# A change to a kernel

A Trainium2 kernel in raw Bass. Each change is traced through the code before it is run; then its result is given, and at the end why.

## The inputs

From the reference program:

~~~python
kernel_name = 'mk_xattn_ffn_d1_seqx_r4_f8a158'
~~~

The reference program's inputs, by name, type and shape:

~~~text
x: float32 [16, 112, 512]
ctx_2048: float32 [16, 375, 512]
mask_BxS2_bk0: bool [16, 375]
L0_ffn_gate_weight: float32 [64, 512]
L0_ffn_gate_up_proj: float32 [64, 384, 512]
L0_ffn_down_proj: float32 [64, 512, 192]
L0_ffn_similarity: float32 [64, 64]
~~~

## The kernel

This version passes the check below. Parts that the changes do not touch are left out, as marked.

~~~python
from contextlib import ExitStack
import concourse.bass as bass
from concourse import mybir
ALU = mybir.AluOpType
ACT = mybir.ActivationFunctionType
AX = mybir.AxisListType.X
F32 = mybir.dt.float32
F32R = mybir.dt.float32r
BF16 = mybir.dt.bfloat16
I32 = mybir.dt.int32
U32 = mybir.dt.uint32
U8 = mybir.dt.uint8
P = 128
B, T, D = 16, 112, 512
M, MC = 375, 125
MK = M // MC
DK = D // P
E, TOPK, SELK = 64, 8, 4
THRESH = 0.5
F = 192
FR = F - P
TOK = B * T
LIST = TOK
UNIT = 256
OVER = 128
PAD_LIST = E * LIST
ROWS = TOK + UNIT
ROW = D + E
PCOLS = 5
NSENT = TOPK - SELK
MAX_OVER = 128
EPS = 1e-5
SCALE = float(D) ** -0.5
NEG = 1e30
LOW_KEY = -87.33
class At:
    def __init__(self, g, off, kind=None):
        self.g, self.off, self.kind = g, off, kind
        self.par = off % 2
        self.turn = g + off // 2 if not isinstance(g, int) or g else off // 2
        self.n = g * 2 + off if not isinstance(g, int) or g else off
    def __sub__(self, lag):
        return At(self.g, self.off - lag, self.kind)
def program(nc, x, ctx, ctxT, mask, gwT, w1, w2a, w2b, sim, out):
    table = nc.dram_tensor("list_table", (PAD_LIST + UNIT, 1), I32, kind="Internal").ap()
    normed = nc.dram_tensor("normed_tokens", (ROWS, ROW), F32, kind="Internal").ap()
    plan_d = nc.dram_tensor("plan_rows", (MAX_OVER, PCOLS), I32, kind="Internal").ap()
    with ExitStack() as stack:
        def sb(name, shape, dt=F32):
            return stack.enter_context(nc.sbuf_tensor(name, shape, dt))
        def two(name, shape, dt=F32):
            return [sb(f"{name}{i}", shape, dt) for i in range(2)]
        def rstd_tiles(name):
            return {k: sb(f"rstd_{name}_{k}", [T, 1]) for k in ("var", "log", "rough", "square", "half", "exact")}
        def sem(name):
            return stack.enter_context(nc.semaphore(name))
        def sem2(name):
            return [sem(f"{name}{i}") for i in range(2)]
        bank = [stack.enter_context(nc.psum_tensor(f"bank{i}", [P, 512], F32)) for i in range(8)]
        ident = sb("ident", [P, P])
        not_ident = sb("not_ident", [E, E])
        tri = sb("tri", [T, T], BF16)
        tri_incl = sb("tri_incl", [E, E], BF16)
        ident_b = sb("ident_b", [E, E], BF16)
        ones_b = sb("ones_b", [P, P], BF16)
        ones_f = sb("ones_f", [E, P])
        col_i = sb("col_i", [P, E], I32)
        col = sb("col", [P, E])
        list_base = sb("list_base", [P, E])
        thr_i = sb("thr_i", [P, E], I32)
        over_thr = sb("over_thr", [P, 12])
        pair_thr = sb("pair_thr", [P, E])
        row_i = sb("row_i", [P, 1], I32)
        row = sb("row", [P, 1])
        zeros = sb("zeros", [P, ROW])
        blank = sb("blank", [E, LIST // UNIT, UNIT], I32)
        sim_s = sb("sim_s", [E, E])
        gw_s = sb("gw_s", [P, DK, E])
# ... lines 79 to 104 left out
        run = two("run", [T, 2, E], BF16)
# ... lines 106 to 108 left out
        s8c = sb("s8c", [T, 1]); s8i = sb("s8i", [T, 1])
        wd = two("wd", [T, E])
        place = sb("place", [T, E]); placed = sb("placed", [T, E]); placed8 = sb("placed8", [T, TOPK])
        slot8 = two("slot8", [T, TOPK], I32)
        token = two("token", [T, 1], I32)
        prim = sb("prim", [E, E]); pen = sb("pen", [E, E]); simd = sb("simd", [E, E])
        sime = sb("sime", [E, E]); cand = sb("cand", [E, E]); candm = sb("candm", [E, E])
        best = sb("best", [E, 8]); bidx = sb("bidx", [E, 8], U32); bidxf = sb("bidxf", [E, 1])
        cp = sb("cp", [E, 1]); tot = sb("tot", [E, 1]); sec = sb("sec", [E, 1])
# ... lines 118 to 120 left out
        nover_b = sb("nover_b", [E, P], BF16); map_b = sb("map_b", [E, P], BF16)
        cum = sb("cum", [P, E]); le = sb("le", [P, E]); len_ = sb("len_", [P, E])
        eid = sb("eid", [P, 1]); pre = sb("pre", [P, 1])
        ohm = sb("ohm", [P, E]); ohs = sb("ohs", [P, E])
# ... lines 125 to 147 left out
        const_pool = sem("const_pool"); const_dve = sem("const_dve"); const_in = sem("const_in")
        filled = sem("filled")
        x_in = sem2("x_in"); xr_in = sem2("xr_in"); ctxT_in = sem2("ctxT_in"); ctx_in = sem2("ctx_in")
        mask_in = sem2("mask_in")
        x1_out = sem2("x1_out"); xn2_out = sem2("xn2_out")
        c_norm = sem("c_norm"); c_normed = sem("c_normed"); c_renorm = sem("c_renorm"); xn_s = sem("xn_s"); xn2_s = sem("xn2_s"); madd_s = sem("madd_s"); wd_out = sem2("wd_out"); wt_early_s = sem("wt_early_s"); wt_s = sem("wt_s"); c_score = sem("c_score"); c_resid = sem("c_resid")
        c_top = sem("c_top"); c_place = sem("c_place")
        xnT_ps = sem("xnT_ps"); score_ps = sem("score_ps"); pT_ps = sem("pT_ps"); read_ps = sem("read_ps")
        xn2T_ps = sem("xn2T_ps"); logit_ps = sem("logit_ps"); place_ps = sem("place_ps")
        xnT_sb = sem("xnT_sb"); probs_sb = sem("probs_sb"); pT_sb = sem("pT_sb"); xn2T_sb = sem("xn2T_sb")
        exps_sb = sem("exps_sb"); rough_a = sem("rough_a"); rough_c = sem("rough_c")
        tabled = sem2("tabled")
        plan_ps = sem("plan_ps"); c_plan = sem("c_plan"); plan_out = sem("plan_out"); plan_in = sem("plan_in")
# ... lines 161 to 165 left out
        xh_s = sem("xh_s"); xl_s = sem("xl_s"); silu_s = sem("silu_s"); h_s = sem("h_s")
        hh_s = sem("hh_s"); hl_s = sem("hl_s"); ys_s = sem("ys_s")
        cleared = sem("cleared"); spacer = sem("spacer")
        NORM, NORMED, SCORE, RESID, RENORM, TOP, PLACE = 3, 4, 2, 6, 4, 9, 11
        def split_wait(eng, s, value):
            wait(eng, s, value)
            if not isinstance(value, int):
                eng.sem_inc(spacer, 1)
        def wait(eng, s, value):
            if not isinstance(value, int) or value > 0:
                eng.wait_ge(s, value)
        class Chain:
            def __init__(self, eng, s, links, n):
                self.eng, self.s, self.links, self.base, self.c = eng, s, links, n * links, 0
            def link(self, ins, alone=False):
                self.c += 1
                ins.then_inc(self.s, 1)
                yield
                if self.c < self.links:
                    (split_wait if alone else wait)(self.eng, self.s, self.base + self.c)
            def done(self):
                assert self.c == self.links, (self.c, self.links)
        def taking_turns(slot, *stages):
            going = []
            batches(slot, *((lag, lambda b, stage=stage: going.append(stage(b))) for lag, stage in stages))
            while going:
                going = [chain for chain in going if next(chain, "ended") != "ended"]
        def phase1(eng, body):
            for n in range(-2, 6):
                body(At(0, n))
            with eng.Fori(3, 7) as g:
                for j in range(2):
                    body(At(g, j))
            for n in range(14, 21):
                body(At(0, n))
        def batches(slot, *stages):
            for lag, stage in stages:
                b = slot - lag
                if not isinstance(b.g, int) or 0 <= b.off < B:
                    stage(b)
        def phase2(eng, pairs, body):
            for n in range(-3, 4):
                body(At(0, n))
            with eng.Fori(2, 30) as g:
                for j in range(2):
                    body(At(g, j, "main"))
            for n in range(60, 68):
                body(At(0, n))
            with eng.Fori(34, pairs + 32) as g:
                for j in range(2):
                    body(At(g, j, "over"))
            for j in range(2):
                body(At(pairs + 32, j, "last"))
        def units(slot, *stages):
            for lag, stage in stages:
                u = slot - lag
                if slot.kind == "last" and u.off >= 0:
                    continue
                if slot.kind is None:
                    if u.off < 0:
                        continue
                    u.kind = "main" if u.off < E else "over"
                if u.kind == "last":
                    u.kind = "over"
                stage(u)
        def only(kind, stage):
            def do(u):
                if u.kind == kind:
                    stage(u)
            return do
        def tiles(u):
            return 2 if u.kind == "main" else 1
        def upto(u, back):
            if u.kind == "main" or (isinstance(u.g, int) and u.off - back < E):
                return (u.n - back + 1) * 2
            return u.n - back + 1 + E
        def before(u):
            return upto(u, 1)
        def before_par(u):
            return u.turn * 2 if u.kind == "main" else u.turn + E // 2
        def turned(u):
            return bank[2 + u.par][:, 0:2 * P].rearrange("p (k t) -> p k t", k=2)
        def pairs_of(eng):
            eng.wait_ge(plan_in, 16)
            return eng.value_load(prow[0:1, 3:4], min_val=3, max_val=59)
        block = stack.enter_context(nc.Block())
        @block.sync
        def _(sp):
            sp.dma_start(gw_s[:], gwT).then_inc(const_in, 16)
            sp.dma_start(sim_s[:], sim).then_inc(const_in, 16)
            def load_early(b):
                split_wait(sp, xn_s, b.n - 1)
                sp.dma_start(xa[b.par][:], x[bass.ds(b.n, 1)].rearrange("a t d -> (a t) d")).then_inc(x_in[b.par], 16)
                split_wait(sp, score_ps, b.n - 1)
                sp.dma_start(ctxT_s[b.par][:], ctxT[bass.ds(b.n, 1)].rearrange("a p c m -> (a p) c m")).then_inc(ctxT_in[b.par], 16)
                split_wait(sp, madd_s, b.n - 1)
                sp.dma_start(mask_s[b.par][:], mask[bass.ds(b.n, 1)].broadcast_to([T, M])).then_inc(mask_in[b.par], 16)
            def load_late(b):
                split_wait(sp, read_ps, b.n - 1)
                sp.dma_start(ctx_s[b.par][:], ctx[bass.ds(b.n, 1)].rearrange("a (c p) d -> (a p) c d", p=MC)).then_inc(ctx_in[b.par], 16)
                split_wait(sp, c_resid, (b.n - 1) * RESID)
                sp.dma_start(xr[b.par][:], x[bass.ds(b.n, 1)].rearrange("a t d -> (a t) d")).then_inc(xr_in[b.par], 16)
            def store(b):
                split_wait(sp, c_resid, b.n * RESID + 3)
                sp.dma_start(out[bass.ds(b.n * T, T), :], x1[b.par][:]).then_inc(x1_out[b.par], 16)
            def store_normed(b):
                split_wait(sp, xn2_s, b.n + 1)
                sp.dma_start(normed[bass.ds(b.n * T, T), 0:D], xn2[b.par][:]).then_inc(xn2_out[b.par], 16)
            def store_weights(b):
                split_wait(sp, c_place, b.n * PLACE + 6)
                sp.dma_start(normed[bass.ds(b.n * T, T), D:ROW], wd[b.par][:]).then_inc(wd_out[b.par], 16)
            def fill(b):
                sp.wait_ge(const_pool, 1)
                sp.dma_start(out[TOK:TOK + P, :], zeros[:, 0:D]).then_inc(filled, 16)
                sp.dma_start(out[TOK + P:ROWS, :], zeros[:, 0:D]).then_inc(filled, 16)
                sp.dma_start(normed[TOK:TOK + P, :], zeros[:]).then_inc(filled, 16)
                sp.dma_start(normed[TOK + P:ROWS, :], zeros[:]).then_inc(filled, 16)
                sp.wait_ge(const_pool, 2)
                sp.dma_start(table[0:PAD_LIST].rearrange("(e n) c -> e (n c)", e=E),
                             blank[:].rearrange("e a b -> e (a b)")).then_inc(filled, 16)
                sp.dma_start(table[PAD_LIST:PAD_LIST + UNIT].rearrange("(o n) c -> o (n c)", o=1),
                             blank[0:1, 0]).then_inc(filled, 16)
            def slot(s):
                batches(s, (-2, load_early), (-1, load_late))
                if isinstance(s.g, int) and s.off == -1:
                    fill(s)
                batches(s, (2, store_normed), (4, store_weights), (1, store))
            phase1(sp, slot)
            sp.wait_ge(c_plan, PLAN)
            sp.dma_start(plan_d, plani[:]).then_inc(plan_out, 16)
            sp.wait_ge(plan_out, 16)
            sp.dma_start(prow[:], plan_d.rearrange("(o r) c -> o (r c)", o=1)).then_inc(plan_in, 16)
            pairs = pairs_of(sp)
            for p in range(2):
                sp.wait_ge(tabled[p], B // 2 * TOPK * 16)
            def expert(u):
                if u.kind == "main":
                    return sp.value_load(prow[0:1, bass.ds(u.n * PCOLS + 2, 1)], min_val=0, max_val=E - 1)
                return sp.value_load(prow[0:1, bass.ds((u.n - E) * PCOLS, 1)], min_val=0, max_val=E - 1)
            def first_entry(u):
                if u.kind == "main":
                    return u.n * LIST
                return sp.value_load(prow[0:1, bass.ds((u.n - E) * PCOLS + 1, 1)], min_val=0, max_val=PAD_LIST)
            def load_list(u, dst, s):
                n = tiles(u)
                rows = table[bass.ds(first_entry(u), n * P), :].rearrange("(p t) c -> p (t c)", p=P)
                sp.dma_start(dst[u.par][:, 0:n], rows).then_inc(s[u.par], 16)
            def load_w1(u):
                split_wait(sp, w1h_s, u.n - 1)
                split_wait(sp, w1l_s, u.n - 1)
                sp.dma_start(raw1[u.par][:], w1[bass.ds(expert(u), 1)].rearrange("a p f -> (a p) f")).then_inc(w1_in[u.par], 16)
            def load_w2(u):
                split_wait(sp, w2h_s, u.n - 1)
                split_wait(sp, w2l_s, u.n - 1)
                e = expert(u)
                sp.dma_start(raw2[u.par][:, 0, :], w2a[bass.ds(e, 1)].rearrange("a p f -> (a p) f")).then_inc(w2_in[u.par], 16)
                sp.dma_start(raw2[u.par][0:FR, 1, :], w2b[bass.ds(e, 1)].rearrange("a p f -> (a p) f")).then_inc(w2_in[u.par], 16)
            def load_for_gather(u):
                split_wait(sp, gathered[u.par], before_par(u) * 16)
                split_wait(sp, held_s, u.n - 1)
                load_list(u, lg, lg_in)
            def slot2(s):
                units(s, (-3, load_for_gather), (-2, load_w1), (-1, load_w2))
            phase2(sp, pairs, slot2)
            n = pairs * 2 + E
            split_wait(sp, scattered, (pairs * 2 + 2 * E) * 16)
# ... lines 332 to 339 left out
        def _(pool):
            nc.gpsimd.memset(zeros[:], 0.0).then_inc(const_pool, 1)
            nc.gpsimd.iota(blank[:], [[0, LIST // UNIT], [1, UNIT]], base=TOK,
                           channel_multiplier=0).then_inc(const_pool, 1)
            nc.gpsimd.memset(ident[:], 0.0).then_inc(cleared, 1)
            nc.gpsimd.memset(tri[:], 1.0).then_inc(cleared, 1)
            nc.gpsimd.memset(tri_incl[:], 1.0).then_inc(cleared, 1)
            nc.gpsimd.memset(ident_b[:], 0.0).then_inc(cleared, 1)
            pool.wait_ge(cleared, 4)
            nc.gpsimd.affine_select(out=ident[:], in_=ident[:], compare_op=ALU.not_equal, fill=1.0, base=0,
                                    pattern=[[-1, P]], channel_multiplier=1).then_inc(const_pool, 1)
            nc.gpsimd.affine_select(out=tri[:], in_=tri[:], compare_op=ALU.is_gt, fill=0.0, base=0,
                                    pattern=[[1, T]], channel_multiplier=-1).then_inc(const_pool, 1)
            nc.gpsimd.affine_select(out=tri_incl[:], in_=tri_incl[:], compare_op=ALU.is_ge, fill=0.0, base=0,
                                    pattern=[[1, E]], channel_multiplier=-1).then_inc(const_pool, 1)
            nc.gpsimd.affine_select(out=ident_b[:], in_=ident_b[:], compare_op=ALU.not_equal, fill=1.0, base=0,
                                    pattern=[[-1, E]], channel_multiplier=1).then_inc(const_pool, 1)
            nc.gpsimd.memset(ones_b[:], 1.0).then_inc(const_pool, 1)
            nc.gpsimd.memset(ones_f[:], 1.0).then_inc(const_pool, 1)
            nc.gpsimd.iota(col_i[:], [[1, E]], base=0, channel_multiplier=0).then_inc(const_pool, 1)
            nc.gpsimd.iota(row_i[:], [[0, 1]], base=0, channel_multiplier=1).then_inc(const_pool, 1)
            for p in range(2):
                nc.gpsimd.iota(token[p][:], [[0, 1]], base=T * (p - 2), channel_multiplier=1).then_inc(const_pool, 1)
                for i in range(NSENT):
                    nc.gpsimd.memset(key[p][:, E + i:E + i + 1], float(i + 1)).then_inc(const_pool, 1)
            for i in range(NSENT):
                nc.gpsimd.memset(key4[:, SELK + i:SELK + i + 1], float(i + 1)).then_inc(const_pool, 1)
            nc.gpsimd.memset(planf[:], 0.0).then_inc(const_pool, 1)
            nc.gpsimd.memset(run[0][:], 0.0).then_inc(const_pool, 1)
            nc.gpsimd.memset(sg[:], 0.0).then_inc(const_pool, 1)
            pool.wait_ge(filled, 6 * 16)
            def enter(b):
                split_wait(pool, c_place, (b.n + 1) * PLACE)
                for k in range(TOPK):
                    pool.indirect_dma_start(table, bass.IndirectOffsetOnAxis(ap=slot8[b.par][:, k:k + 1], axis=0),
                                            token[b.par][:], None).then_inc(tabled[b.par], 16)
            phase1(pool, lambda s: batches(s, (4, enter)))
            pairs = pairs_of(pool)
            for p in range(2):
                pool.wait_ge(xn2_out[p], B // 2 * 16)
                pool.wait_ge(wd_out[p], B // 2 * 16)
                pool.wait_ge(x1_out[p], B // 2 * 16)
            def gather(u):
                split_wait(pool, lg_in[u.par], (u.turn + 1) * 16)
                split_wait(pool, xT_ps, upto(u, 2))
                split_wait(pool, wt_early_s, upto(u, 2))
                split_wait(pool, passed_s, u.n - 1)
                n = tiles(u)
                nc.gpsimd.tensor_copy(lists[0][u.par][:, 0:n], lg[u.par][:, 0:n]).then_inc(held_s, 1)
# ... lines 389 to 402 left out
            def hand_list(u):
                split_wait(pool, held_s, u.n + 1)
                split_wait(pool, taken_s, u.n - 1)
                n = tiles(u)
                nc.gpsimd.tensor_copy(lists[1][u.par][:, 0:n], lists[0][u.par][:, 0:n]).then_inc(passed_s, 1)
            def take_list(u):
                split_wait(pool, passed_s, u.n + 1)
                split_wait(pool, scattered, upto(u, 2) * 16)
                n = tiles(u)
                nc.gpsimd.tensor_copy(ls[u.par][:, 0:n], lists[1][u.par][:, 0:n]).then_inc(taken_s, 1)
            def scatter(u):
                split_wait(pool, taken_s, u.n + 1)
                split_wait(pool, ys_s, before(u) + tiles(u))
                split_wait(pool, scattered, before(u) * 16)
                for t in range(tiles(u)):
                    pool.indirect_dma_start(out, bass.IndirectOffsetOnAxis(ap=ls[u.par][:, t:t + 1], axis=0),
                                            ys[u.par][:, t, :], None, compute_op=ALU.add).then_inc(scattered, 16)
            phase2(pool, pairs, lambda s: units(s, (2, take_list), (0, hand_list), (0, weights_early), (-2, gather), (2, scatter)))
        @block.vector
        def _(dve):
            v = nc.vector
            dve.wait_ge(const_pool, CONSTS)
            v.tensor_copy(col[:], col_i[:]).then_inc(const_dve, 1)
            v.tensor_copy(row[:], row_i[:]).then_inc(const_dve, 1)
            v.tensor_scalar(not_ident[:], ident[0:E, 0:E], -1.0, 1.0, ALU.mult, ALU.add).then_inc(const_dve, 1)
            dve.wait_ge(const_dve, 3)
            v.tensor_scalar(list_base[:], col[:], -float(LIST), float(PAD_LIST), ALU.mult, ALU.add).then_inc(const_dve, 1)
            v.tensor_scalar(over_thr[:], col[:, 0:12], float(OVER), float(UNIT), ALU.mult, ALU.add).then_inc(const_dve, 1)
            v.tensor_scalar(pair_thr[:], col[:], 2.0, 6.0, ALU.mult, ALU.add).then_inc(const_dve, 1)
            dve.wait_ge(const_dve, 6)
            def norm(b):
                ch = Chain(dve, c_norm, NORM, b.n)
                dve.wait_ge(x_in[b.par], (b.turn + 1) * 16)
                wait(dve, xn_s, b.n)
                yield from ch.link(v.bn_stats(st_a[:], xa[b.par][:]), alone=True)
                yield from ch.link(v.bn_aggr(mv_a[:], st_a[:]))
                yield from ch.link(v.tensor_scalar(rstd_a["var"][:], mv_a[:, 1:2], EPS, None, ALU.add))
                ch.done()
            def newton(ch, r):
                yield from ch.link(v.tensor_tensor(r["square"][:], r["rough"][:], r["rough"][:], ALU.mult))
                yield from ch.link(v.tensor_scalar(r["half"][:], r["square"][:], r["var"][:], -0.5, ALU.mult, ALU.mult))
                yield from ch.link(v.scalar_tensor_tensor(r["exact"][:], r["half"][:], 1.5, r["rough"][:], ALU.add, ALU.mult))
            def normed_x(b):
                ch = Chain(dve, c_normed, NORMED, b.n)
                dve.wait_ge(rough_a, (b.n + 1) * 2)
                yield from newton(ch, rstd_a)
                yield from ch.link(v.tensor_scalar(shift_a[:], mv_a[:, 0:1], -1.0, rstd_a["exact"][:], ALU.mult, ALU.mult))
                ch.done()
            def norm_and_scale(b):
                yield from norm(b)
                yield from normed_x(b)
# ... lines 454 to 501 left out
            def place_entries(b):
# ... lines 503 to 508 left out
                yield from ch.link(v.reciprocal(s8i[:], s8c[:]))
                wait(dve, wd_out[b.par], b.turn * 16)
                yield from ch.link(v.tensor_scalar(wd[b.par][:], pm[:], s8i[:], None, ALU.mult))
                dve.wait_ge(place_ps, b.n + 1)
                yield from ch.link(v.tensor_tensor(place[:], list_base[0:T, :], bank[6][0:T, 0:E], ALU.subtract))
                yield from ch.link(v.tensor_tensor(placed[:], place[:], mk[b.par][:, 1, :], ALU.mult), alone=True)
                yield from ch.link(v.max(placed8[:], placed[:]))
                wait(dve, tabled[b.par], b.turn * TOPK * 16)
                yield from ch.link(v.tensor_scalar(slot8[b.par][:], placed8[:], -1.0, float(PAD_LIST), ALU.mult, ALU.add))
                yield from ch.link(v.tensor_scalar(token[b.par][:], token[b.par][:], 2 * T, None, ALU.add))
                ch.done()
            def slot(s):
                taking_turns(s, (4, place_entries), (3, top), (-1, norm_and_scale), (2, renormed_x))
                taking_turns(s, (0, score))
                taking_turns(s, (1, resid))
            phase1(dve, slot)
            ch = Chain(dve, c_plan, PLAN, 0)
            def step(ins):
                for _ in ch.link(ins):
                    pass
            dve.wait_ge(const_in, 32)
            dve.wait_ge(plan_ps, 1)
            step(v.tensor_scalar(prim[:], bank[7][0:E, 0:E], 0.0, None, ALU.is_gt))
            step(v.tensor_copy(cp[:], bank[7][0:E, 64:65]))
            step(v.tensor_copy(tot[:], bank[7][0:E, 80:81]))
            step(v.tensor_tensor(simd[:], sim_s[:], not_ident[:], ALU.mult))
            step(v.tensor_tensor(sime[:], simd[:], ident[0:E, 0:E], ALU.add))
            step(v.tensor_tensor(candm[:], sime[:], prim[:], ALU.mult))
# ... lines 537 to 549 left out
            step(v.tensor_scalar(map_b[:], ones_f[:], mapping[:], None, ALU.mult))
            assert ch.c == PLAN_A
            dve.wait_ge(plan_ps, 2)
            step(v.tensor_scalar(le[:], bank[7][:, 128:192], row[:], None, ALU.is_le))
            step(v.tensor_reduce(eid[:], le[:], AX, ALU.add))
            step(v.tensor_tensor(len_[:], bank[7][:, 192:256], le[:], ALU.mult))
            step(v.tensor_reduce(pre[:], len_[:], AX, ALU.add))
            step(v.tensor_scalar(ohs[:], col[:], eid[:], None, ALU.is_equal))
            step(v.tensor_tensor(ohm[:], bank[7][:, 256:320], ohs[:], ALU.mult))
            step(v.tensor_reduce(planf[:, 0:1], ohm[:], AX, ALU.add))
            step(v.tensor_tensor(rel[:], row[:], pre[:], ALU.subtract))
            step(v.tensor_scalar(relv[:], rel[:], float(OVER), float(UNIT), ALU.mult, ALU.add))
            step(v.tensor_scalar(real[:], eid[:], float(E), relv[:], ALU.is_lt, ALU.mult))
            step(v.scalar_tensor_tensor(planf[:, 1:2], eid[:], float(LIST), real[:], ALU.mult, ALU.add))
            step(v.tensor_copy(planf[0:E, 2:3], mapping[:]))
            step(v.tensor_copy(cum[:], bank[7][:, 128:192]))
            step(v.tensor_scalar(pairs_is[:], pair_thr[:], cum[:, E - 1:E], None, ALU.is_lt))
            step(v.tensor_reduce(pre[:], pairs_is[:], AX, ALU.add))
            step(v.tensor_scalar(planf[:, 3:4], pre[:], 3.0, None, ALU.add))
# ... lines 569 to 572 left out
            def h_products(u):
                W = tiles(u) * P
# ... lines 575 to 588 left out
            def h_low(u):
                W = tiles(u) * P
# ... lines 591 to 595 left out
            def x_low(u):
                wait(dve, gu_ps, u.n - 1)
                for t in range(tiles(u)):
                    dve.wait_ge(xh_s, before(u) + t + 1)
                    v.tensor_tensor(xl[u.par][:, :, t * P:(t + 1) * P], bank[6 + t][:].rearrange("p (c t) -> p c t", c=DK),
                                    xh[u.par][:, :, t * P:(t + 1) * P].bitcast(F32), ALU.subtract).then_inc(xl_s, 1)
            def w1_low(u):
                dve.wait_ge(w1h_s, u.n + 1)
                wait(dve, gu_ps, u.n - 1)
                v.tensor_tensor(w1l[u.par][:].rearrange("p c f -> p (c f)"), raw1[u.par][:],
                                w1h[u.par][:].rearrange("p c f -> p (c f)").bitcast(F32), ALU.subtract).then_inc(w1l_s, 1)
            def w2_low(u):
                dve.wait_ge(w2h_s, u.n + 1)
                wait(dve, y_ps, upto(u, 2))
                v.tensor_tensor(w2l[u.par][:], raw2[u.par][:, 0, :], w2h[u.par][:, 0, :].bitcast(F32), ALU.subtract)
                v.tensor_tensor(w2h[u.par][FR:P, 1, :], raw2[u.par][0:FR, 1, :], w2h[u.par][0:FR, 1, :].bitcast(F32),
                                ALU.subtract).then_inc(w2l_s, 1)
            def weights(u):
                wait(dve, wt_early_s, before(u) + tiles(u))
                wait(dve, ys_s, upto(u, 2))
                v.tensor_copy(wt[u.par][:, 0:tiles(u)], wt_early[u.par][:, 0:tiles(u)]).then_inc(wt_s, 1)
# ... lines 617 to 620 left out
        def _(act):
            a = nc.scalar
            def copy_pT(b):
                act.wait_ge(pT_ps, b.n + 1)
                wait(act, read_ps, b.n - 1)
                a.copy(pT[b.par][:], bank[2][0:MC, 0:MK * T].rearrange("p (c t) -> p c t", c=MK)).then_inc(pT_sb, 1)
            def copy_xn2T(b):
                act.wait_ge(xn2T_ps, b.n + 1)
                wait(act, logit_ps, b.n - 1)
                a.copy(xn2T[b.par][:], bank[4][:, 0:DK * T].rearrange("p (c t) -> p c t", c=DK)).then_inc(xn2T_sb, 1)
            def exps(b):
                act.wait_ge(c_top, b.n * TOP + 2)
                wait(act, c_place, (b.n - 1) * PLACE)
                a.activation(eall[b.par][:], key[b.par][:, 0:E], ACT.Exp, accum_out=esum[b.par][:]).then_inc(exps_sb, 1)
            def mask_add(b):
                act.wait_ge(mask_in[b.par], (b.turn + 1) * 16)
                wait(act, c_score, (b.n - 1) * SCORE)
                a.activation(madd[b.par][:], mask_s[b.par][:], ACT.Copy, scale=NEG, bias=-NEG).then_inc(madd_s, 1)
            def norm_x(b):
                act.wait_ge(c_normed, (b.n + 1) * NORMED)
                wait(act, xnT_ps, b.n - 1)
                a.activation(xn[b.par][:], xa[b.par][:], ACT.Identity, bias=shift_a[:], scale=rstd_a["exact"][:]).then_inc(xn_s, 1)
            def norm_x1(b):
                act.wait_ge(c_renorm, (b.n + 1) * RENORM)
                wait(act, xn2T_ps, b.n - 1)
                wait(act, xn2_out[b.par], b.turn * 16)
                a.activation(xn2[b.par][:], x1[b.par][:], ACT.Identity, bias=shift_c[:], scale=rstd_c["exact"][:]).then_inc(xn2_s, 1)
# ... lines 648 to 653 left out
            def copy_xnT(b):
                act.wait_ge(xnT_ps, b.n + 1)
                wait(act, score_ps, b.n - 1)
                a.copy(xnT[b.par][:], bank[0][:, 0:DK * T].rearrange("p (c t) -> p c t", c=DK)).then_inc(xnT_sb, 1)
            def rough(s, c, links, r):
                def stage(b):
                    act.wait_ge(c, (b.n + 1) * links)
                    a.activation(r["log"][:], r["var"][:], ACT.Ln).then_inc(s, 1)
                    act.wait_ge(s, b.n * 2 + 1)
                    a.activation(r["rough"][:], r["log"][:], ACT.Exp, scale=-0.5).then_inc(s, 1)
                return stage
# ... lines 665 to 670 left out
            def silu(u):
                W = tiles(u) * P
# ... lines 673 to 680 left out
            def h_high(u):
                W = tiles(u) * P
# ... lines 683 to 701 left out
            def w1_high(u):
                act.wait_ge(w1_in[u.par], (u.turn + 1) * 16)
                wait(act, gu_ps, u.n - 1)
                a.copy(w1h[u.par][:].rearrange("p c f -> p (c f)"), raw1[u.par][:]).then_inc(w1h_s, 1)
            def w2_high(u):
                act.wait_ge(w2_in[u.par], (u.turn + 1) * 32)
                wait(act, y_ps, upto(u, 2))
                a.copy(w2h[u.par][:, 0, :], raw2[u.par][:, 0, :])
                a.copy(w2h[u.par][0:FR, 1, :], raw2[u.par][0:FR, 1, :]).then_inc(w2h_s, 1)
            phase2(act, pairs, lambda s: units(s, (1, silu), (-1, w1_high), (1, h_high), (2, y_out), (-1, x_high), (0, w2_high)))
        @block.tensor
        def _(pe):
# ... lines 714 to 743 left out
            def logits(b):
                pe.wait_ge(xn2T_sb, b.n + 1)
                wait(pe, c_top, b.n * TOP)
                for c in range(DK):
                    mm = pe.matmul(bank[5][0:T, 0:E], xn2T[b.par][:, c, :], gw_s[:, c, :],
                                   start=(c == 0), stop=(c == DK - 1))
                mm.then_inc(logit_ps, 1)
            def places(b):
                pe.wait_ge(c_top, (b.n + 1) * TOP)
                wait(pe, c_place, b.n * PLACE)
                pe.matmul(bank[6][0:T, 0:E], tri[:], mk[b.par][:, 1, :], start=True, stop=False)
                mm = pe.matmul(bank[6][0:T, 0:E], ones_b[0:T, 0:T], run[b.par][:, 1, :], start=False, stop=True)
                mm.then_inc(place_ps, 1)
            def turn_xn(b):
                pe.wait_ge(xn_s, b.n + 1)
                wait(pe, xnT_sb, b.n)
                for c in range(DK):
                    mm = pe.transpose(bank[0][:, c * T:(c + 1) * T], xn[b.par][:, c * P:(c + 1) * P], ident[0:T, 0:T])
                mm.then_inc(xnT_ps, 1)
            phase1(pe, lambda s: batches(s, (1, turn_probs), (0, scores), (1, readout), (2, turn_xn2),
                                         (-1, turn_xn), (2, logits), (3, places)))
            pe.wait_ge(c_top, B * TOP)
            pe.matmul(bank[7][0:E, 0:E], ones_b[0:T, 0:E], run[0][:, 0, :], start=True, stop=True)
            pe.matmul(bank[7][0:E, 64:80], run[0][:, 0, :], ones_b[0:T, 0:16], start=True, stop=True)
            pe.matmul(bank[7][0:E, 80:96], run[0][:, 1, :], ones_b[0:T, 0:16], start=True, stop=True).then_inc(plan_ps, 1)
            pe.wait_ge(c_plan, PLAN_A)
            pe.matmul(bank[7][:, 128:192], nover_b[:], tri_incl[:], start=True, stop=True)
            pe.matmul(bank[7][:, 192:256], nover_b[:], ident_b[:], start=True, stop=True)
            pe.matmul(bank[7][:, 256:320], map_b[:], ident_b[:], start=True, stop=True).then_inc(plan_ps, 1)
            pairs = pairs_of(pe)
            def turn_rows(u):
                pe.wait_ge(gathered[u.par], (before_par(u) + tiles(u)) * 16)
                wait(pe, xh_s, before(u))
                wait(pe, xl_s, before(u))
                for t in range(tiles(u)):
                    for c in range(DK):
                        mm = pe.transpose(bank[6 + t][:, c * P:(c + 1) * P], xg[u.par][:, t, c * P:(c + 1) * P], ident[:])
                    mm.then_inc(xT_ps, 1)
            def gate_up(u):
                W = tiles(u) * P
# ... lines 784 to 810 left out
            def down(u):
# ... lines 812 to 814 left out
                for t in range(tiles(u)):
# ... lines 816 to 820 left out
                    pe.matmul(o, hh[u.par][:, 1, s], w2h[u.par][:, 1, :], start=False, stop=False)
                    pe.matmul(o, hl[u.par][0:FR, 1, s], w2h[u.par][0:FR, 1, :], start=False, stop=True).then_inc(y_ps, 1)
            phase2(pe, pairs, lambda s: units(s, (-1, turn_rows), (1, only("over", turn_h)), (0, gate_up), (1, down)))
CONSTS = 15 + 3 * NSENT
PLAN_A = 20
PLAN = PLAN_A + 18
def kernel(x, ctx_2048, mask_BxS2_bk0, L0_ffn_gate_weight, L0_ffn_gate_up_proj, L0_ffn_down_proj, L0_ffn_similarity):
    import numpy as np
    import concourse.bacc as bacc
    from concourse.bass_utils import run_bass_kernel_spmd
    ctx = np.asarray(ctx_2048)
    ctxT = ctx.transpose(0, 2, 1).reshape(B, DK, P, M).transpose(0, 2, 1, 3)
    gwT = np.asarray(L0_ffn_gate_weight).T.reshape(DK, P, E).transpose(1, 0, 2)
    gu = np.asarray(L0_ffn_gate_up_proj)
    gate, up = gu[:, :F], gu[:, F:]
    w1 = np.concatenate([gate[:, :P], up[:, :P], gate[:, P:], up[:, P:]], axis=1)
    w1 = w1.transpose(0, 2, 1).reshape(E, DK, P, 2 * F).transpose(0, 2, 1, 3).reshape(E, P, DK * 2 * F)
    w2 = np.asarray(L0_ffn_down_proj).transpose(0, 2, 1)
    data = {
        "in_x": np.asarray(x), "in_ctx": ctx, "in_ctxT": ctxT,
        "in_mask": np.asarray(mask_BxS2_bk0), "in_gwT": gwT, "in_w1": w1,
        "in_w2a": w2[:, :P], "in_w2b": w2[:, P:], "in_sim": np.asarray(L0_ffn_similarity),
    }
    data = {k: np.ascontiguousarray(a) for k, a in data.items()}
    nc = bacc.Bacc("TRN2", target_bir_lowering=False, num_devices=1)
    args = [nc.dram_tensor(k, a.shape, mybir.dt.from_np(a.dtype), kind="ExternalInput").ap() for k, a in data.items()]
    args.append(nc.dram_tensor("out_rows", (ROWS, D), F32, kind="ExternalOutput").ap())
    program(nc, *args)
    rows = run_bass_kernel_spmd(nc, [data], core_ids=[0]).results[0]["out_rows"]
    return rows[:TOK].reshape(B, T, D)
~~~

## The check

Each version is built for the chip and then run in the instruction-level simulator with its race detector on. The run must end, and the outputs must be finite and agree with the reference within bounds. A version can fail by a data race, a semaphore race, a deadlock, NaN or inf, wrong values, a read of memory that it has not written, or a refusal by the build. The simulator fills memory that was never written with NaN and refuses most reads of bytes that still belong to an earlier tile.

## Change 1, to the kernel above

~~~diff
--- before.py
+++ after.py
@@ -27,6 +27,7 @@
 ROWS = TOK + UNIT
 ROW = D + E
 PCOLS = 5
+ENTERS = T * TOPK // P
 NSENT = TOPK - SELK
 MAX_OVER = 128
 EPS = 1e-5
@@ -67,7 +68,9 @@
         col_i = sb("col_i", [P, E], I32)
         col = sb("col", [P, E])
         list_base = sb("list_base", [P, E])
-        thr_i = sb("thr_i", [P, E], I32)
+        spread_to = sb("spread_to", [T, P])
+        turn_of = sb("turn_of", [T, P - T, ENTERS])
+        column_is = sb("column_is", [T, ENTERS])
         over_thr = sb("over_thr", [P, 12])
         pair_thr = sb("pair_thr", [P, E])
         row_i = sb("row_i", [P, 1], I32)
@@ -109,8 +112,9 @@
         s8c = sb("s8c", [T, 1]); s8i = sb("s8i", [T, 1])
         wd = two("wd", [T, E])
         place = sb("place", [T, E]); placed = sb("placed", [T, E]); placed8 = sb("placed8", [T, TOPK])
-        slot8 = two("slot8", [T, TOPK], I32)
-        token = two("token", [T, 1], I32)
+        last8 = sb("last8", [T, ENTERS])
+        slot8 = two("slot8", [P, ENTERS], I32)
+        token = two("token", [P, ENTERS], I32)
         prim = sb("prim", [E, E]); pen = sb("pen", [E, E]); simd = sb("simd", [E, E])
         sime = sb("sime", [E, E]); cand = sb("cand", [E, E]); candm = sb("candm", [E, E])
         best = sb("best", [E, 8]); bidx = sb("bidx", [E, 8], U32); bidxf = sb("bidxf", [E, 1])
@@ -151,9 +155,9 @@
         mask_in = sem2("mask_in")
         x1_out = sem2("x1_out"); xn2_out = sem2("xn2_out")
         c_norm = sem("c_norm"); c_normed = sem("c_normed"); c_renorm = sem("c_renorm"); xn_s = sem("xn_s"); xn2_s = sem("xn2_s"); madd_s = sem("madd_s"); wd_out = sem2("wd_out"); wt_early_s = sem("wt_early_s"); wt_s = sem("wt_s"); c_score = sem("c_score"); c_resid = sem("c_resid")
-        c_top = sem("c_top"); c_place = sem("c_place")
+        c_top = sem("c_top"); c_place = sem("c_place"); c_slots = sem("c_slots")
         xnT_ps = sem("xnT_ps"); score_ps = sem("score_ps"); pT_ps = sem("pT_ps"); read_ps = sem("read_ps")
-        xn2T_ps = sem("xn2T_ps"); logit_ps = sem("logit_ps"); place_ps = sem("place_ps")
+        xn2T_ps = sem("xn2T_ps"); logit_ps = sem("logit_ps"); place_ps = sem("place_ps"); spread_ps = sem("spread_ps")
         xnT_sb = sem("xnT_sb"); probs_sb = sem("probs_sb"); pT_sb = sem("pT_sb"); xn2T_sb = sem("xn2T_sb")
         exps_sb = sem("exps_sb"); rough_a = sem("rough_a"); rough_c = sem("rough_c")
         tabled = sem2("tabled")
@@ -166,7 +170,7 @@
         xh_s = sem("xh_s"); xl_s = sem("xl_s"); silu_s = sem("silu_s"); h_s = sem("h_s")
         hh_s = sem("hh_s"); hl_s = sem("hl_s"); ys_s = sem("ys_s")
         cleared = sem("cleared"); spacer = sem("spacer")
-        NORM, NORMED, SCORE, RESID, RENORM, TOP, PLACE = 3, 4, 2, 6, 4, 9, 11
+        NORM, NORMED, SCORE, RESID, RENORM, TOP, PLACE, SLOTS = 3, 4, 2, 6, 4, 9, 10, 2
         def split_wait(eng, s, value):
             wait(eng, s, value)
             if not isinstance(value, int):
@@ -251,8 +255,7 @@
         block = stack.enter_context(nc.Block())
         @block.sync
         def _(sp):
-            sp.dma_start(gw_s[:], gwT).then_inc(const_in, 16)
-            sp.dma_start(sim_s[:], sim).then_inc(const_in, 16)
+            FILL_AT = 0
             def load_early(b):
                 split_wait(sp, xn_s, b.n - 1)
                 sp.dma_start(xa[b.par][:], x[bass.ds(b.n, 1)].rearrange("a t d -> (a t) d")).then_inc(x_in[b.par], 16)
@@ -287,7 +290,10 @@
                              blank[0:1, 0]).then_inc(filled, 16)
             def slot(s):
                 batches(s, (-2, load_early), (-1, load_late))
-                if isinstance(s.g, int) and s.off == -1:
+                if isinstance(s.g, int) and s.off == -2:
+                    sp.dma_start(gw_s[:], gwT).then_inc(const_in, 16)
+                    sp.dma_start(sim_s[:], sim).then_inc(const_in, 16)
+                if isinstance(s.g, int) and s.off == FILL_AT:
                     fill(s)
                 batches(s, (2, store_normed), (4, store_weights), (1, store))
             phase1(sp, slot)
@@ -296,8 +302,6 @@
             sp.wait_ge(plan_out, 16)
             sp.dma_start(prow[:], plan_d.rearrange("(o r) c -> o (r c)", o=1)).then_inc(plan_in, 16)
             pairs = pairs_of(sp)
-            for p in range(2):
-                sp.wait_ge(tabled[p], B // 2 * TOPK * 16)
             def expert(u):
                 if u.kind == "main":
                     return sp.value_load(prow[0:1, bass.ds(u.n * PCOLS + 2, 1)], min_val=0, max_val=E - 1)
@@ -324,8 +328,19 @@
                 split_wait(sp, gathered[u.par], before_par(u) * 16)
                 split_wait(sp, held_s, u.n - 1)
                 load_list(u, lg, lg_in)
+            first = [At(0, n, "main") for n in range(2)]
+            load_w1(first[0])
+            load_w1(first[1])
+            load_w2(first[0])
+            for p in range(2):
+                sp.wait_ge(tabled[p], B // 2 * ENTERS * 16)
+            def later(n, stage):
+                def do(u):
+                    if not isinstance(u.n, int) or u.n >= n:
+                        stage(u)
+                return do
             def slot2(s):
-                units(s, (-3, load_for_gather), (-2, load_w1), (-1, load_w2))
+                units(s, (-2, later(2, load_w1)), (-3, load_for_gather), (-1, later(1, load_w2)))
             phase2(sp, pairs, slot2)
             n = pairs * 2 + E
             split_wait(sp, scattered, (pairs * 2 + 2 * E) * 16)
@@ -345,7 +360,9 @@
             nc.gpsimd.memset(tri[:], 1.0).then_inc(cleared, 1)
             nc.gpsimd.memset(tri_incl[:], 1.0).then_inc(cleared, 1)
             nc.gpsimd.memset(ident_b[:], 0.0).then_inc(cleared, 1)
-            pool.wait_ge(cleared, 4)
+            nc.gpsimd.memset(spread_to[:], 1.0).then_inc(cleared, 1)
+            nc.gpsimd.memset(turn_of[:], 0.0).then_inc(cleared, 1)
+            pool.wait_ge(cleared, 6)
             nc.gpsimd.affine_select(out=ident[:], in_=ident[:], compare_op=ALU.not_equal, fill=1.0, base=0,
                                     pattern=[[-1, P]], channel_multiplier=1).then_inc(const_pool, 1)
             nc.gpsimd.affine_select(out=tri[:], in_=tri[:], compare_op=ALU.is_gt, fill=0.0, base=0,
@@ -358,8 +375,19 @@
             nc.gpsimd.memset(ones_f[:], 1.0).then_inc(const_pool, 1)
             nc.gpsimd.iota(col_i[:], [[1, E]], base=0, channel_multiplier=0).then_inc(const_pool, 1)
             nc.gpsimd.iota(row_i[:], [[0, 1]], base=0, channel_multiplier=1).then_inc(const_pool, 1)
+            nc.gpsimd.affine_select(out=spread_to[:], in_=spread_to[:], compare_op=ALU.is_ge, fill=0.0, base=T * ENTERS,
+                                    pattern=[[-ENTERS, P]], channel_multiplier=1).then_inc(cleared, 1)
+            nc.gpsimd.affine_select(out=turn_of[:], in_=turn_of[:], compare_op=ALU.not_equal, fill=1.0, base=0,
+                                    pattern=[[-ENTERS, P - T], [-1, ENTERS]], channel_multiplier=1).then_inc(const_pool, 1)
             for p in range(2):
-                nc.gpsimd.iota(token[p][:], [[0, 1]], base=T * (p - 2), channel_multiplier=1).then_inc(const_pool, 1)
+                nc.gpsimd.iota(token[p][:], [[1, ENTERS]], base=T * (p - 2) - T * ENTERS,
+                               channel_multiplier=ENTERS).then_inc(cleared, 1)
+            pool.wait_ge(cleared, 9)
+            nc.gpsimd.affine_select(out=spread_to[:], in_=spread_to[:], compare_op=ALU.is_ge, fill=0.0,
+                                    base=-T * ENTERS + ENTERS - 1, pattern=[[ENTERS, P]], channel_multiplier=-1
+                                    ).then_inc(const_pool, 1)
+            for p in range(2):
+                nc.gpsimd.iota(token[p][0:T, :], [[0, ENTERS]], base=T * (p - 2), channel_multiplier=1).then_inc(const_pool, 1)
                 for i in range(NSENT):
                     nc.gpsimd.memset(key[p][:, E + i:E + i + 1], float(i + 1)).then_inc(const_pool, 1)
             for i in range(NSENT):
@@ -369,10 +397,10 @@
             nc.gpsimd.memset(sg[:], 0.0).then_inc(const_pool, 1)
             pool.wait_ge(filled, 6 * 16)
             def enter(b):
-                split_wait(pool, c_place, (b.n + 1) * PLACE)
-                for k in range(TOPK):
+                split_wait(pool, c_slots, (b.n + 1) * SLOTS)
+                for k in range(ENTERS):
                     pool.indirect_dma_start(table, bass.IndirectOffsetOnAxis(ap=slot8[b.par][:, k:k + 1], axis=0),
-                                            token[b.par][:], None).then_inc(tabled[b.par], 16)
+                                            token[b.par][:, k:k + 1], None).then_inc(tabled[b.par], 16)
             phase1(pool, lambda s: batches(s, (4, enter)))
             pairs = pairs_of(pool)
             for p in range(2):
@@ -421,15 +449,6 @@
         @block.vector
         def _(dve):
             v = nc.vector
-            dve.wait_ge(const_pool, CONSTS)
-            v.tensor_copy(col[:], col_i[:]).then_inc(const_dve, 1)
-            v.tensor_copy(row[:], row_i[:]).then_inc(const_dve, 1)
-            v.tensor_scalar(not_ident[:], ident[0:E, 0:E], -1.0, 1.0, ALU.mult, ALU.add).then_inc(const_dve, 1)
-            dve.wait_ge(const_dve, 3)
-            v.tensor_scalar(list_base[:], col[:], -float(LIST), float(PAD_LIST), ALU.mult, ALU.add).then_inc(const_dve, 1)
-            v.tensor_scalar(over_thr[:], col[:, 0:12], float(OVER), float(UNIT), ALU.mult, ALU.add).then_inc(const_dve, 1)
-            v.tensor_scalar(pair_thr[:], col[:], 2.0, 6.0, ALU.mult, ALU.add).then_inc(const_dve, 1)
-            dve.wait_ge(const_dve, 6)
             def norm(b):
                 ch = Chain(dve, c_norm, NORM, b.n)
                 dve.wait_ge(x_in[b.par], (b.turn + 1) * 16)
@@ -511,16 +530,36 @@
                 yield from ch.link(v.tensor_scalar(wd[b.par][:], pm[:], s8i[:], None, ALU.mult))
                 dve.wait_ge(place_ps, b.n + 1)
                 yield from ch.link(v.tensor_tensor(place[:], list_base[0:T, :], bank[6][0:T, 0:E], ALU.subtract))
+                wait(dve, spread_ps, b.n)
                 yield from ch.link(v.tensor_tensor(placed[:], place[:], mk[b.par][:, 1, :], ALU.mult), alone=True)
                 yield from ch.link(v.max(placed8[:], placed[:]))
-                wait(dve, tabled[b.par], b.turn * TOPK * 16)
-                yield from ch.link(v.tensor_scalar(slot8[b.par][:], placed8[:], -1.0, float(PAD_LIST), ALU.mult, ALU.add))
+                yield from ch.link(v.tensor_scalar(last8[:], column_is[:], placed8[:, TOPK - 1:TOPK], None, ALU.mult))
+                ch.done()
+            def publish(b):
+                ch = Chain(dve, c_slots, SLOTS, b.n)
+                dve.wait_ge(spread_ps, b.n + 1)
+                wait(dve, tabled[b.par], b.turn * ENTERS * 16)
+                yield from ch.link(v.tensor_scalar(slot8[b.par][:], bank[7][:, 384:384 + ENTERS], -1.0, float(PAD_LIST), ALU.mult, ALU.add))
                 yield from ch.link(v.tensor_scalar(token[b.par][:], token[b.par][:], 2 * T, None, ALU.add))
                 ch.done()
+            def constants():
+                dve.wait_ge(const_pool, CONSTS)
+                v.tensor_copy(col[:], col_i[:]).then_inc(const_dve, 1)
+                v.tensor_copy(row[:], row_i[:]).then_inc(const_dve, 1)
+                v.tensor_scalar(not_ident[:], ident[0:E, 0:E], -1.0, 1.0, ALU.mult, ALU.add).then_inc(const_dve, 1)
+                v.tensor_reduce(column_is[:], turn_of[:].rearrange("t p c -> t c p"), AX, ALU.add).then_inc(const_dve, 1)
+                dve.wait_ge(const_dve, 4)
+                v.tensor_scalar(list_base[:], col[:], -float(LIST), float(PAD_LIST), ALU.mult, ALU.add).then_inc(const_dve, 1)
+                v.tensor_scalar(over_thr[:], col[:, 0:12], float(OVER), float(UNIT), ALU.mult, ALU.add).then_inc(const_dve, 1)
+                v.tensor_scalar(pair_thr[:], col[:], 2.0, 6.0, ALU.mult, ALU.add).then_inc(const_dve, 1)
+                dve.wait_ge(const_dve, 7)
             def slot(s):
                 taking_turns(s, (4, place_entries), (3, top), (-1, norm_and_scale), (2, renormed_x))
                 taking_turns(s, (0, score))
+                if isinstance(s.g, int) and s.off == -1:
+                    constants()
                 taking_turns(s, (1, resid))
+                taking_turns(s, (4, publish))
             phase1(dve, slot)
             ch = Chain(dve, c_plan, PLAN, 0)
             def step(ins):
@@ -754,13 +793,18 @@
                 pe.matmul(bank[6][0:T, 0:E], tri[:], mk[b.par][:, 1, :], start=True, stop=False)
                 mm = pe.matmul(bank[6][0:T, 0:E], ones_b[0:T, 0:T], run[b.par][:, 1, :], start=False, stop=True)
                 mm.then_inc(place_ps, 1)
+            def spread(b):
+                pe.wait_ge(c_place, (b.n + 1) * PLACE)
+                wait(pe, c_slots, b.n * SLOTS)
+                pe.matmul(bank[7][:, 384:384 + ENTERS], ident[0:T, :], placed8[:, 0:ENTERS], start=True, stop=False)
+                pe.matmul(bank[7][:, 384:384 + ENTERS], spread_to[:], last8[:], start=False, stop=True).then_inc(spread_ps, 1)
             def turn_xn(b):
                 pe.wait_ge(xn_s, b.n + 1)
                 wait(pe, xnT_sb, b.n)
                 for c in range(DK):
                     mm = pe.transpose(bank[0][:, c * T:(c + 1) * T], xn[b.par][:, c * P:(c + 1) * P], ident[0:T, 0:T])
                 mm.then_inc(xnT_ps, 1)
-            phase1(pe, lambda s: batches(s, (1, turn_probs), (0, scores), (1, readout), (2, turn_xn2),
+            phase1(pe, lambda s: batches(s, (1, turn_probs), (0, scores), (1, readout), (4, spread), (2, turn_xn2),
                                          (-1, turn_xn), (2, logits), (3, places)))
             pe.wait_ge(c_top, B * TOP)
             pe.matmul(bank[7][0:E, 0:E], ones_b[0:T, 0:E], run[0][:, 0, :], start=True, stop=True)
@@ -821,7 +865,7 @@
                     pe.matmul(o, hh[u.par][:, 1, s], w2h[u.par][:, 1, :], start=False, stop=False)
                     pe.matmul(o, hl[u.par][0:FR, 1, s], w2h[u.par][0:FR, 1, :], start=False, stop=True).then_inc(y_ps, 1)
             phase2(pe, pairs, lambda s: units(s, (-1, turn_rows), (1, only("over", turn_h)), (0, gate_up), (1, down)))
-CONSTS = 15 + 3 * NSENT
+CONSTS = 17 + 3 * NSENT
 PLAN_A = 20
 PLAN = PLAN_A + 18
 def kernel(x, ctx_2048, mask_BxS2_bk0, L0_ffn_gate_weight, L0_ffn_gate_up_proj, L0_ffn_down_proj, L0_ffn_similarity):
~~~

### Trace

1. The diff, hunk by hunk.
   - `ENTERS = T * TOPK // P` = 896 // 128 = 7.
   - SBUF: `thr_i` goes. `spread_to` [112,128], `turn_of` [112,16,7], `column_is` [112,7] and `last8` [112,7] come. `slot8` and `token` become [128,7].
   - Semaphores `c_slots` and `spread_ps` are new; PLACE 11 becomes 10, SLOTS = 2.
   - SP: `gw_s` and `sim_s` loads move to slot -2 and `fill` to slot 0. The first weight loads move ahead of the `tabled` wait, and the unit order changes.
   - Pool: new constants, with `cleared` up to 9; `enter` issues 7 DMAs of 128 rows.
   - DVE: the constants block moves into slot -1; `place_entries` ends at `last8`; `publish` reads bank 7 columns 384:391.
   - PE: `spread` writes bank 7 columns 384:391 at lag 4.
   - CONSTS becomes 17 + 3*NSENT.

2. Do the new constants hold the right ones? `turn_of` is 1 where t - 7p - c = 0, and the reduce over p gives `column_is[t,c]` = 1 for t % 7 = c. `spread_to` keeps t >= 7(j-112), then t <= 7(j-112)+6. Row t = 0 goes to j = 112, t = 55 to j = 119, t = 111 to j = 127. Every j below 112 has upper bound at most -1, so it is zero. Thus partition j >= 112, column c receives `placed8[t,7]` with t = 7(j-112)+c.

3. Do the tokens match? The first iota gives T(p-2) - 784 + c + 7j, which at j = 112 is T(p-2) + c, and at j = 127, c = 6 is T(p-2) + 111. Rows 0:T are rewritten with T(p-2)+t in all seven columns. `publish` adds 2T before use, so batch 0 starts at 0 and batch 1 at 112. The 784 + 112 = 896 entries are all present, once each.

4. Pool ordering. `cleared` gets 4 + 2 memsets = 6, which `pool.wait_ge(cleared, 6)` covers. The first `spread_to` select and two token iotas make 9, which the second wait covers before either buffer is rewritten. `const_pool` now has 10 up to `row_i`, `turn_of` 11, `spread_to` 12, tokens 14, keys 22, `key4` 26, and `planf`, `run`, `sg` 29. CONSTS = 17 + 12 = 29. These close.

5. Chain counts. The old chain ended place 7, placed 8, max 9, slot8 10, token 11; now it ends place 7, placed 8, max 9, last8 10, so PLACE = 10. The `wd` link stays number 6, as `store_weights` expects. `publish` has 2 links. For b = 0, `enter` waits 2; b = 7 waits 16; b = 15 waits 32. `tabled[par]` grows by 112 per batch; publish(15), turn 7, waits 784, which is all seven earlier odd batches. The reuse of `slot8` and `token` is closed.

6. Are `placed8` and `last8` protected from the next batch? `wait(dve, spread_ps, b.n)` precedes `placed`, and both writes follow it. `spread` waits `(b.n + 1) * PLACE`. Between batches, bank 7 is guarded by `wait(pe, c_slots, b.n * SLOTS)`. The operands are legal: fp32 SBUF inputs, K = 112, M = 128, N = 7, PSUM output in one bank. The pair opens with `start=True`, so the second product accumulates on set bits. Values stay at or below 114688.

7. Can the new handshake deadlock? In slot 4, PE does turn_probs(3), scores(4), readout(3), then spread(0). DVE does place_entries(0), whose place_ps came in PE slot 3, before score(4) and resid(3), then publish(0). Scores and readout precede spread on PE, so neither engine waits backwards in the printed lines. SP reaches `fill` in slot 0 after load_early(2), which needs xn_s, score_ps and madd_s at 1, none of which needs `filled`. No cycle appears.

8. The moved DVE wait: who depended on it? In slot -1, `norm_and_scale` for batch 0 now runs before `dve.wait_ge(const_pool, CONSTS)`. Then norm_x(0) raises `xn_s`, and `turn_xn(0)` reads `ident[0:T, 0:T]` after `pe.wait_ge(xn_s, b.n + 1)`. Previously that chain implied that the Pool constants were complete; now it does not. The opening PE lines are left out. `logits` reads `gw_s` with no printed `const_in` wait, so some startup wait is evidently in the hidden lines, but whether it covers `const_pool` cannot be settled. This stays open and is not charged as a fault.

9. Other moved DVE constants: `column_is` is first read by place_entries(0) in slot 4, after `dve.wait_ge(const_dve, 4)` and 7. `list_base` follows likewise. The `key` sentinels are first needed at slot 3.

10. SP phase 2. `first[0]` and `first[1]` load w1, and `first[0]` loads w2, with counts 16 and 32. `later(2, ...)` and `later(1, ...)` skip exactly those units; loop units have non-int `n` and pass. `prow` is ready after `pairs_of`. List reads still follow `tabled` >= 8*7*16 = 896. load_w1(s+2) now stands ahead of load_for_gather(s+3), but it waits for w1_high(s), which depends on earlier gathers only. This closes.

11. The end of phase 1 on bank 7. Slot 19 runs spread(15) on PE and publish(15) on DVE. Slot 20 has no PE batch: the largest lag is 4, giving batch 16. So after
   `pe.matmul(... spread_to[:], last8[:], start=False, stop=True).then_inc(spread_ps, 1)`
   PE goes straight to `pe.wait_ge(c_top, B * TOP)` = 144. top(15) ran in slot 18, and DVE had to pass it to reach place_entries(15), so the wait is already met. PE then issues `pe.matmul(bank[7][0:E, 0:E], ones_b[0:T, 0:E], run[0][:, 0, :], start=True, stop=True)`.

12. What does DVE do meanwhile? `dve.wait_ge(spread_ps, b.n + 1)` opens at 16, and the tensor_scalar reads `bank[7][:, 384:384 + ENTERS]` on partitions 0..127. Is anything between that read and the three plan matmuls? The read raises c_slots from 30 to 31. The only PE wait on `c_slots` is inside `spread`, with value 30 for b = 15. No later printed PE wait precedes the plan products. The first wait that would order them, `pe.wait_ge(c_plan, PLAN_A)`, comes after them.

13. Do disjoint columns save it? Columns 0:64, 64:80 and 80:96 differ from 384:391, and `start=True` clears bits, not data, so the numbers alone would survive. The Trainium skill's page on PSUM says that a TensorE write and a VectorE read in the same bank and 32-partition quadrant collide even at different addresses, and must be guarded by bank. Quadrants 0 and 1 are shared here. The old code had no DVE read of bank 7 before `plan_ps`, so this exposure is new.

14. Timing: DVE starts from the completion of spread(15), and the three products follow spread(15) directly on PE. DVE may also be held by `tabled[1]` >= 784, which could move its read past the three products. The missing order holds on every schedule; the overlap in time is only likely.

15. Weighing. Arithmetic, counts, startup of the new constants and table entries close. The unordered bank 7 accesses at the end of phase 1 are shown by printed lines. The `ident` dependence is a second possible race of the same kind, met earlier if hidden waits do not cover it. The forecast is a data race by PSUM bank conflict; the remaining doubt is whether the detector judges disjoint columns of one bank when the accesses do not overlap in time.

Verdict before the run: it fails with a data race (chance of passing: 36 in 100).

### Result

The version failed with a data race.

~~~text
PsumBankConflict: PSUM bank conflict (core 0): DVE READ(bank7) and the earlier PE WRITE(bank7) both use PSUM bank 7, partitions 0-31, and nothing orders them: the earlier instruction is PE instruction #419 and engine DVE is only synchronized with PE instructions through #416.
Prior Instruction I-5510 :  PE Matmult out=[dt.float32@bank7_set+80:[[512, 64], [1, 16]]] in=[dt.bfloat16@ones_b_set:[[128, 112], [1, 16]], dt.bfloat16@run0_set+64:[[128, 112], [1, 64]]] start_tensor_calc=True stop_tensor_calc=True tile_size=(128, 64) tile_position=(0, 0)  update:S[plan_ps]++1
Current Instruction I-3537 : DVE TensorScalarPtr wait:S[tabled1]>=784 out=[dt.int32@slot81_set:[[7, 128], [1, 7]]] in=[dt.float32@bank7_set+384:[[512, 128], [1, 7]], -1, 114688] op0=AluOpType.mult reverse0=False op1=AluOpType.add reverse1=False apply_transpose=False is_tensor_scalar_addr=False is_scalar_tensor_tensor=False is_tensor_tensor_scan=False negate_second_output=False  update:S[c_slots]++1
~~~

## Trying a fix

Steps 11 and 12 found it: the TensorScalarPtr is the slot8[1] read in publish(15), held by tabled1 >= 784, and the Matmult at column 80 is the third plan product. PE needs c_slots at B * SLOTS = 32 before the first plan product writes bank 7.

~~~diff
--- before.py
+++ after.py
@@ -808,4 +808,5 @@
                                          (-1, turn_xn), (2, logits), (3, places)))
             pe.wait_ge(c_top, B * TOP)
+            pe.wait_ge(c_slots, B * SLOTS)
             pe.matmul(bank[7][0:E, 0:E], ones_b[0:T, 0:E], run[0][:, 0, :], start=True, stop=True)
             pe.matmul(bank[7][0:E, 64:80], run[0][:, 0, :], ones_b[0:T, 0:16], start=True, stop=True)
~~~

The last c_slots increment follows the read of columns 384:391, so all three plan products come after it. Sixteen batches of two links give exactly 32. publish(15) needs only spread(15) and Pool's earlier entries, so no cycle arises. The startup ident order of step 8 likely holds, since the run reached the end of phase 1. The remaining risk is a later fault, in the plan or the early weight loads. Chance of passing: 88 in 100.

The patched version passed the check.

The passing run, in the simulator and not on a chip, confirms that the wait for `c_slots` at 32 orders the last bank 7 read before the plan products, and that no later fault was hidden. It cures the fault. The read itself raises `c_slots` to 31, so 32 also waits for the `token` update. The patch gives up running the three products while `publish(15)` waits for `tabled[1]`. The forecast's startup `ident` order was a guess at left-out lines.

## Why change 1 failed

The deciding rule, in the message and on the Trainium skill's PSUM page, is that accesses of two engines that nothing orders still conflict in different columns of one bank and quadrant. Before the change no printed DVE read of bank 7 stood ahead of `plan_ps`, so the `c_top` wait was enough for the printed lines. A chip would be harmed if the accesses overlap in time: the page reports error 1004 and wrong data for colliding readers. That timing was not run on a chip.

The trace in hindsight. The forecast was right. Steps 11 to 13 decided it: they hold as to the pair, the bank and the missing order. On recount `CONSTS` is 29, `c_top` 144, `spread_ps` 16, `c_slots` 30 before the last read, and `tabled` 784.

Step 12's "No later printed PE wait precedes the plan products" is false as written: the `c_top` wait of step 11 does. It counts the links of `top(15)` and so does not order the read of `publish(15)`, and the finding stands.

Step 13's "The old code had no DVE read of bank 7 before `plan_ps`" rests on left-out lines of `score`, `resid` and `top`. Step 9's slot for the `key` sentinels rests on the left-out `top`.

The lines behind step 8's doubt over `ident` are the same in the patched version, which the simulator accepted, so the checker found no race there. Step 15's doubt about disjoint columns is settled for the checker: it objects.

To carry over. When a change adds a per-batch read of a PSUM bank by one engine, follow the last batch out of the loop and find the wait that orders that read before the next phase's TensorE writes to the same bank and 32-partition quadrant, whatever the columns.
